# A change to a kernel

A Trainium2 kernel in raw Bass. Each change is traced through the code before it is run; then its result is given, and at the end why.

## The kernel

This version passes the check below. Parts that the changes do not touch are left out, as marked.

~~~python
# ... lines 1 to 3 stand in the diff
F32 = mybir.dt.float32
I32 = mybir.dt.int32
BF16 = mybir.dt.bfloat16
ALU = mybir.AluOpType
ACT = mybir.ActivationFunctionType
AX = mybir.AxisListType
P = 128
G = 4
RING = 4
# ... lines 13 to 17 left out
PASSES_MAX = 4096
# ... lines 19 to 21 left out
BATCH = 3
TINY = 1e-30
RMAX = bass.bass_isa.ReduceOp.max
PAD_DST = 1 << 20
AHEAD = 5
# ... lines 27 to 32 stand in the diff
    counted = rounds is None
    if counted:
        rounds = (count - head - tail) // unroll
# ... lines 36 to 46 left out
    if counted:
        for i in range(head + rounds * unroll, count + last):
# ... lines 49 to 66 left out
def gnn_moe_kernel(nc, E, x, x_turned, src_cols, dst_cols, dst_flat, dst_last, W, a_src, a_dst, gate_w, gate_b, w1, b1, w2, b2, gamma, beta, out):
    N, D = out.shape
    HEADS, DH = a_src.shape
    EXPERTS, _, F = w1.shape
    TOP = 2
    NT = -(-N // P)
    REST = N - (NT - 1) * P
    KD = D // P
    FC = F // P
    ROW = D + HEADS
    CHUNKS = -(-E // P)
    GROUPS = -(-CHUNKS // G)
    assert GROUPS * G * P > E
    TILE_SPAN = 1 << (NT - 1).bit_length()
    assert GROUPS * RING * TILE_SPAN < 1 << 24
# ... lines 82 to 87 stand in the diff
    TILES = HEAD + -(-(MOST - HEAD) // DR) * DR
    assert N * TOP // P > HEAD
    z_table = nc.dram_tensor("z_table", [NT * P, ROW], F32).ap()
# ... lines 91 to 94 left out
    def sem(name):
        return nc.alloc_semaphore(name=name)
    def sb(ctx, name, shape, dt=F32):
        return ctx.enter_context(nc.sbuf_tensor(name, shape, dt))
    def ps(ctx, name, shape=(P, 512)):
        return ctx.enter_context(nc.psum_tensor(name, list(shape), F32))
    def over(ap, shape):
        return ap.to_broadcast(shape)
    with whole:
        xs = sb(whole, "xs", [P, NT, D])
# ... lines 105 to 113 left out
        ones = sb(attention, "ones", [P, P])
        iota_p = sb(attention, "iota_p", [P, 1])
        iota_f = sb(attention, "iota_f", [P, 512])
        gate_row = sb(attention, "gate_row", [P, EXPERTS])
# ... lines 118 to 120 left out
        acc = sb(attention, "acc", [P, NT, ROW])
# ... lines 122 to 125 left out
        gate = sb(attention, "gate", [P, KD, EXPERTS])
        logits = sb(attention, "logits", [P, NT, EXPERTS])
# ... lines 128 to 137 left out
        npass_i = sb(graph, "npass_i", [P, 1], I32)
# ... lines 139 to 149 left out
            def step(instruction):
                count[0] += 1
                instruction.then_inc(semaphore, 1)
                eng.wait_ge(semaphore, base + count[0])
# ... lines 154 to 168 left out
        a_last_f = sem("a_last_f"); a_last_ps = sem("a_last_ps"); a_ge = sem("a_ge"); a_cnt = sem("a_cnt")
        a_stats = sem("a_stats"); a_var = sem("a_var"); a_root = sem("a_root"); a_waug = sem("a_waug")
        a_z_ps = sem("a_z_ps")
        a_spread = sem("a_spread"); a_all = sem("a_all"); a_passes = sem("a_passes")
        a_mod = sem("a_mod"); a_mod_saved = sem("a_mod_saved")
        a_z = sem("a_z"); a_store = [sem(f"a_store{i}") for i in range(ZR)]
        with ExitStack() as ctx:
            stats = sb(ctx, "stats_a", [P, NT, 6])
# ... lines 177 to 182 left out
            wprod = sb(ctx, "wprod", [P, 2, KD, D])
            last_i = sb(ctx, "last_i", [1, FULL], I32)
            last_f = sb(ctx, "last_f", [1, FULL])
# ... lines 186 to 192 stand in the diff
            spread_all = sb(ctx, "spread_all", [P, 2, 2 * HEADS])
            npass_f = sb(ctx, "npass_f", [P, 2])
            z_out = sb(ctx, "z_out", [P, ZR, D + 2 * HEADS])
            psA = [ps(ctx, f"psA{i}") for i in range(3)]
            psZ = [ps(ctx, f"psZa{i}") for i in range(4)]
            psW = ps(ctx, "psWa")
# ... lines 199 to 202 left out
            def _(sp):
                sp.dma_start(wcat[:, :, 0:D], W).then_inc(a_w, 16)
                def load_rows(part):
                    at = slice(part * PART, min((part + 1) * PART, NT))
                    if part:
                        sp.dma_start(xs[:, at, :], x[:, at, :]).then_inc(a_x[part], 16)
                    else:
                        for i, landed in enumerate(a_piece):
                            piece = slice(i * PIECE, (i + 1) * PIECE)
                            sp.dma_start(xs[:, piece, :], x[:, piece, :]).then_inc(landed, 16)
                def load_turned(i):
                    at = slice(i * PIECE, min((i + 1) * PIECE, NT))
                    sp.dma_start(acc[:, at, 0:D], x_turned[:, at, :]).then_inc(a_xT[i], 16)
# ... lines 216 to 222 left out
                for to, r in ((gate_row[:, :], gate_b), (affine[:, 0:D], gamma), (affine[:, D:2 * D], beta)):
                    sp.dma_start(to, over(r.unsqueeze(0), [P, to.shape[-1]])).then_inc(a_late, 16)
                sp.dma_start(gate[:, :, :], gate_w.rearrange("(c p) e -> p c e", p=P)).then_inc(a_late, 16)
# ... lines 226 to 247 left out
            def _(act):
                for i, r in enumerate((a_src, a_dst)):
                    act.dma_start(rows_bc[:, i * D:(i + 1) * D], over(r.rearrange("h d -> (h d)").unsqueeze(0), [P, D])).then_inc(a_rows, 16)
# ... lines 251 to 264 left out
                def copy_z(t, s, r):
# ... lines 266 to 272 left out
                    nc.scalar.activation(z_out[:, s % ZR, :], psZ[s % 4][:, 0:D + 2 * HEADS], ACT.Copy,
                                         scale=rstd[:, bass.ds(t, 1)]).then_inc(a_z, 1)
                pipeline(act, NT, PART, PART, [(next_root, 0), (copy_z, 0), (zero_sums, 0)], tail=PART + 1)
            @block.gpsimd
            def _(pool):
# ... lines 278 to 320 left out
            def _(dve):
# ... lines 322 to 338 left out
                def tile_stats(t, s, r):
                    nc.vector.bn_stats(stats[:, bass.ds(t, 1), :].rearrange("p o s -> p (o s)"),
                                       xs[:, bass.ds(t, 1), :].rearrange("p o c -> p (o c)")).then_inc(a_stats, 1)
# ... lines 342 to 377 left out
                SH = 2 * HEADS
                def find_spread(i, lo, hi):
                    per_head = esed[:, lo:hi, 0:HEADS].rearrange("p t h -> p h t")
# ... lines 381 to 383 left out
                def aside(t, s, r):
# ... lines 385 to 389 left out
                    if t == TABLES:
                        dve.wait_ge(a_last, 16)
                        nc.vector.tensor_copy(last_f[:, :], last_i[:, :]).then_inc(a_last_f, 1)
                        step(nc.vector.tensor_scalar(thr[:, 0:1], iota_p[:, :], float(P), float(P), ALU.mult, ALU.add))
                    if t == TABLES + 3:
                        dve.wait_ge(a_last_ps, 1)
# ... lines 396 to 405 stand in the diff
                                                            in1=iota_f[0:1, 0:VISITS], op0=ALU.mult, op1=ALU.add))
                        step(nc.vector.tensor_scalar(visit_slot[:, :], visit_group[:, :], RING - 1, None, ALU.bitwise_and))
                        step(nc.vector.tensor_copy(visit_word[:, :], visit_slot[:, :]))
                        step(nc.vector.scalar_tensor_tensor(out=visit_word[:, MSG_TO_ACC:VISITS], in0=visit_tile[:, 0:VISITS - MSG_TO_ACC],
                                                            scalar=float(RING), in1=visit_slot[:, MSG_TO_ACC:VISITS], op0=ALU.mult, op1=ALU.add))
                        step(nc.vector.scalar_tensor_tensor(out=visit_word[:, 0:VISITS - SOON], in0=visit_group[:, SOON:VISITS],
                                                            scalar=float(RING * TILE_SPAN), in1=visit_word[:, 0:VISITS - SOON], op0=ALU.mult, op1=ALU.add))
                        step(nc.vector.memset(group_free[:, 0:RING], 0))
                        step(nc.vector.tensor_tensor(group_free[:, RING - 1:GROUPS + 1], psA[2][0:1, 0:GROUPS - RING + 2],
# ... lines 415 to 422 left out
                dve.wait_ge(a_all, 2)
                step(nc.vector.tensor_tensor(spread_all[:, 0, :], spread_all[:, 0, :], spread_all[:, 1, :], ALU.max))
# ... lines 425 to 431 stand in the diff
            @block.tensor
            def _(pe):
                pe.wait_ge(a_const, 5)
                pe.wait_ge(a_waug, 2)
                for c in range(KD):
                    summed = nc.tensor.matmul(psW[:, 0:D + 2 * HEADS], ones[:, :], wcat[:, c, :], start=c == 0, stop=c == KD - 1)
                summed.then_inc(a_sums, 1)
                def aside(t, s, r):
                    if not isinstance(t, int):
                        return
                    if t == TABLES + 1:
                        pe.wait_ge(a_last_f, 1)
                        nc.tensor.matmul(psA[0][:, 0:FULL], ones[0:1, :], last_f[0:1, :], start=True, stop=True).then_inc(a_last_ps, 1)
                    if t == TABLES + 4:
# ... lines 446 to 451 stand in the diff
                    if s == 0:
                        pe.wait_ge(a_turned, r + 1)
                    if not early(t, 4):
                        pe.wait_ge(a_z, t - 3)
                    for c in range(KD):
                        last = nc.tensor.matmul(psZ[s % 4][:, 0:D + 2 * HEADS], acc[:, t, c * P:(c + 1) * P],
                                                centred[:, c, :], start=c == 0, stop=c == KD - 1)
                    last.then_inc(a_z_ps, 1)
# ... lines 460 to 467 left out
        b_pstep = sem("b_pstep"); b_nodes = sem("b_nodes")
        b_group = sem("b_group")
        PAIRED, PAIRS = ROWS // 2, -(-GROUPS // 2)
        b_dst = [sem(f"b_dst{i}") for i in range(PAIRED)]; b_rows = sem("b_rows")
# ... lines 472 to 502 stand in the diff
        MR = 4
        with ExitStack() as ctx:
# ... lines 505 to 507 left out
            decided = sb(ctx, "decided", [P, NT, HEADS])
            pass_tmp = sb(ctx, "pass_tmp", [P, NT, HEADS])
            passes_left = sb(ctx, "passes_left", [P, 32])
            rden_b = pass_tmp
            ring = sb(ctx, "ring", [P, RING, G, ROW])
            es_edge = sb(ctx, "es_edge", [P, 4, G, HEADS])
            S = sb(ctx, "S", [P, MR, G, P])
            ST = sb(ctx, "ST", [P, MR, G * P], BF16)
            dst_bc = sb(ctx, "dst_bc", [P, ROWS, G * P], BF16)
            dest_sum = sb(ctx, "dest_sum", [P, 4, G, SH])
            earg = sb(ctx, "earg", [P, 4, 3, G * HEADS])
            msg = sb(ctx, "msg", [P, MR, G, ROW])
# ... lines 520 to 527 stand in the diff
            xnT = sb(ctx, "xnTb", [P, XN, D])
            def dest_of(s):
                return psE[s // BANKED][:, (s % BANKED) * G * THIRDS * SH:(s % BANKED + 1) * G * THIRDS * SH]
            block = ctx.enter_context(nc.Block())
            @block.sync
            def _(sp):
                npass = sp.value_load(npass_i[0:1, 0:1], min_val=1, max_val=PASSES_MAX)
                with sp.Fori(0, npass) as k:
                    def uses(s):
                        return len(range(s, GROUPS, RING))
                    def relay(g, s, r):
                        sp.wait_ge(b_landed[s], 16 * G * (k * uses(s) + r + 1))
                        sp.nop().then_inc(b_group, 1)
                    def load_pair(g, at):
                        sp.dma_start(dst_bc[:, 2 * at:2 * at + 2, :].rearrange("p o f -> p (o f)"),
                                     over(dst_rows[bass.ds(g * (G * P), 2 * G * P)].unsqueeze(0), [P, 2 * G * P])).then_inc(b_dst[at], 16)
                    def replace_pair(g, at):
                        done = sp.value_load(group_free[0:1, g + 1 - ROWS + RING:g + 2 - ROWS + RING], min_val=1, max_val=VISITS)
                        sp.wait_ge(b_ST, done)
                        load_pair(g, at)
                    def relay_pair(at, r):
                        sp.wait_ge(b_dst[at], 16 * (r + 1))
                        sp.nop().then_inc(b_rows, 1)
# ... lines 551 to 559 left out
                        if g % 2 and g // 2 + PAIRED < PAIRS:
                            replace_pair(g + ROWS - 1, g // 2 % PAIRED)
                    for at in range(PAIRED):
# ... lines 563 to 569 stand in the diff
                    sp.wait_ge(b_over, 4 * k + 4)
                    sp.sem_inc(apart, 1)
                    sp.sem_clear(range(b_pstep.num, b_saved[-1].num + 1))
                    sp.sem_inc(b_go, 1)
            @block.gpsimd
            def _(pool):
                npass = pool.value_load(npass_i[0:1, 0:1], min_val=1, max_val=PASSES_MAX)
                with pool.Fori(0, npass) as k:
                    def gather(g, s, r):
                        done = pool.value_load(group_free[0:1, bass.ds(g, 1)], min_val=0, max_val=VISITS)
                        pool.wait_ge(b_msg, done + 1)
# ... lines 581 to 591 left out
            def _(dve):
# ... lines 593 to 596 left out
                with dve.Fori(0, npass) as k:
                    dve.sem_inc(b_msg, 1)
                    made = [0]
                    def pass_step(instruction):
                        made[0] += 1
                        instruction.then_inc(b_pstep, 1)
                        dve.wait_ge(b_pstep, made[0])
                    den = acc[:, :, D:ROW]
                    pass_step(nc.vector.tensor_scalar(decided[:, :, :], den, DECIDED, None, ALU.is_ge))
                    pass_step(nc.vector.tensor_tensor(pass_tmp[:, :, :], esed[:, :, HEADS:SH],
                                                      over(level[:, :].unsqueeze(1), [P, NT, HEADS]), ALU.add))
                    pass_step(nc.vector.scalar_tensor_tensor(out=pass_tmp[:, :, :], in0=pass_tmp[:, :, :], scalar=SLOPE,
                                                             in1=pass_tmp[:, :, :], op0=ALU.mult, op1=ALU.max))
                    pass_step(nc.vector.scalar_tensor_tensor(out=nodes[:, :, HEADS:SH], in0=decided[:, :, :], scalar=FAR,
                                                             in1=pass_tmp[:, :, :], op0=ALU.mult, op1=ALU.add))
                    pass_step(nc.vector.tensor_copy(node_thirds[:, :, 0, :], nodes[:, :, :]))
                    pass_step(nc.vector.tensor_tensor(nodes_rest[:, :, :], nodes[:, :, :], node_thirds[:, :, 0, :], ALU.subtract))
                    pass_step(nc.vector.tensor_copy(node_thirds[:, :, 1, :], nodes_rest[:, :, :]))
                    pass_step(nc.vector.tensor_tensor(node_thirds[:, :, 2, :], nodes_rest[:, :, :], node_thirds[:, :, 1, :], ALU.subtract))
# ... lines 616 to 625 stand in the diff
                    dve.sem_inc(apart, 1)
                    def make_ST(v, s, r):
                        if early(v, SOON):
# ... lines 629 to 632 left out
                        dve.wait_ge(b_rows, (group >> 1) + 1)
                        if not early(v, MR):
                            dve.wait_ge(b_dest, v - MR + 1)
                        nc.vector.tensor_scalar(ST[:, s % MR, :], dst_bc[:, bass.ds(slot, 1), :].rearrange("p o f -> p (o f)"), iota_p[:, 0:1], None, ALU.is_equal).then_inc(b_ST, 1)
                    def one_hot(v, s, r):
                        dve.wait_ge(b_p, v + 1)
                        if not early(v, MR):
                            dve.wait_ge(b_sum, v - MR + 1)
                        nc.vector.tensor_tensor(S[:, s % MR, :, :], over(iota_f[:, 0:P].unsqueeze(1), [P, G, P]),
                                                over(psP[s % 2][:, G * HEADS:G * HEADS + G].unsqueeze(2), [P, G, P]), ALU.is_equal).then_inc(b_S, 1)
                    def e_sum(v, s, r):
                        dve.wait_ge(b_dest, min(v + BANKED - s % BANKED, VISITS))
                        nc.vector.tensor_reduce(dest_sum[:, s % 4, :, :], dest_of(s).rearrange("p (g k c) -> p g c k", g=G, k=THIRDS),
                                                AX.X, ALU.add).then_inc(b_estep, 1)
                    def e_add(v, s, r):
                        dve.wait_ge(b_es, v + 1)
                        dve.wait_ge(b_estep, 4 * v + 1)
                        nc.vector.tensor_tensor(earg[:, s % 4, 0, :].rearrange("p (g h) -> p g h", g=G),
                                                es_edge[:, s % 4, :, :], dest_sum[:, s % 4, :, 0:HEADS], ALU.add).then_inc(b_estep, 1)
                    def e_lrelu(v, s, r):
                        dve.wait_ge(b_estep, 4 * v + 2)
                        nc.vector.scalar_tensor_tensor(out=earg[:, s % 4, 1, :], in0=earg[:, s % 4, 0, :], scalar=SLOPE,
                                                       in1=earg[:, s % 4, 0, :], op0=ALU.mult, op1=ALU.max).then_inc(b_estep, 1)
                    def e_shift(v, s, r):
                        dve.wait_ge(b_estep, 4 * v + 3)
                        nc.vector.tensor_tensor(earg[:, s % 4, 2, :].rearrange("p (g h) -> p g h", g=G),
                                                earg[:, s % 4, 1, :].rearrange("p (g h) -> p g h", g=G),
                                                dest_sum[:, s % 4, :, HEADS:SH], ALU.subtract).then_inc(b_estep, 1)
                    def e_clamp(v, s, r):
                        dve.wait_ge(b_estep, 4 * v + 4)
                        nc.vector.tensor_scalar(earg[:, s % 4, 0, :], earg[:, s % 4, 2, :], 0.0, None, ALU.min).then_inc(b_arg, 1)
                    settled = [0]
                    def fin_step(instruction):
                        settled[0] += 1
                        instruction.then_inc(b_fstep, 1)
                        dve.wait_ge(b_fstep, settled[0])
                    def finish(i):
# ... lines 670 to 699 stand in the diff
                                                                        op0=ALU.mult, op1=ALU.mult))
                                dve.sem_inc(b_ready, 1)
# ... lines 702 to 708 stand in the diff
                    def message(v, s, r):
                        slot = word[0] & (RING - 1)
                        dve.wait_ge(b_p, v + 1)
                        nc.vector.tensor_tensor(msg[:, s % MR, :, 0:D].rearrange("p g (h d) -> p g h d", h=HEADS),
                                                ring[:, bass.ds(slot, 1), :, 0:D].rearrange("p o g (h d) -> p (o g) h d", h=HEADS),
                                                over(psP[s % 2][:, 0:G * HEADS].rearrange("p (g h) -> p g h", g=G).unsqueeze(3),
                                                     [P, G, HEADS, DH]), ALU.mult).then_inc(b_msg, 1)
                    def accumulate(v, s, r):
                        if isinstance(v, int) and v + MSG_TO_ACC >= VISITS:
                            tile = dve.value_load(visit_tile[0:1, v:v + 1], min_val=0, max_val=NT - 1)
                        else:
                            tile = ((word[0] >> (RING.bit_length() - 1)) & (TILE_SPAN - 1)).with_bounds(min_val=0, max_val=NT - 1)
# ... lines 721 to 726 stand in the diff
                                                       (accumulate, AHEAD + 1 + MSG_TO_ACC), (e_shift, AHEAD), (one_hot, AHEAD + 1),
                                                       (e_clamp, AHEAD), (message, AHEAD + 1), (finish, None)], steps=FINISH)
                    dve.wait_ge(b_acc, VISITS)
                    dve.wait_ge(b_log, NT)
# ... lines 731 to 733 left out
            def _(act):
                npass = act.value_load(npass_i[0:1, 0:1], min_val=1, max_val=PASSES_MAX)
                with act.Fori(0, npass) as k:
                    held = []
                    def locate(v, s, r):
                        group = held.pop(0)
                        if not early(v, 2):
                            act.wait_ge(b_msg, v)
                        nc.scalar.activation(psP[s % 2][:, G * HEADS:G * HEADS + G], dst_col[:, bass.ds(group * G, G)], ACT.Identity,
                                             bias=visit_base[:, v:v + 1])
                    def open_group(v, s, r):
                        group = act.value_load(visit_group[0:1, v:v + 1], min_val=0, max_val=GROUPS - 1)
                        held.append(group)
                        slot = group & (RING - 1)
                        act.wait_ge(b_group, group + 1)
                        if not early(v, 4):
                            act.wait_ge(b_arg, v - 3)
                        nc.scalar.copy(es_edge[:, s % 4, :, :],
                                       ring[:, bass.ds(slot, 1), :, D:ROW].rearrange("p o g h -> p (o g) h")).then_inc(b_es, 1)
                    def exponent(v, s, r):
                        act.wait_ge(b_arg, v + 1)
                        if not early(v, MR):
                            act.wait_ge(b_sum, v - MR + 1)
                        nc.scalar.activation(msg[:, s % MR, :, D:ROW], earg[:, s % 4, 0, :].rearrange("p (g h) -> p g h", g=G),
# ... lines 758 to 773 stand in the diff
                        if i in NORMED:
                            t, p = NORMED[i]
                            act.wait_ge(b_ready, p + 1)
                            if t >= XN:
                                act.wait_ge(b_xT_ps, t - XN + 1)
                                act.wait_ge(b_saved[t % XN], 16 * (t // XN))
                            nc.scalar.activation(xn[:, t % XN, :], xs[:, t, :], ACT.Identity, bias=shift[:, t:t + 1], scale=rstd[:, t:t + 1]).then_inc(b_xn, 1)
                        if i - 1 in NORMED:
                            t, _ = NORMED[i - 1]
                            act.wait_ge(b_xn, t + 1)
                            act.dma_start(norm_rows[t * P:(t + 1) * P, :], xn[:, t % XN, :]).then_inc(b_saved[t % XN], 16)
                        if i - 3 in NORMED:
                            t, _ = NORMED[i - 3]
                            act.wait_ge(b_xT_ps, t + 1)
                            if t >= XN:
                                act.wait_ge(b_log_ps, t - XN + 1)
                            nc.scalar.copy(xnT[:, t % XN, :], psT[:, 0:D]).then_inc(b_xT, 1)
                    written_out(VISITS, SR, [(open_group, AHEAD + 2), (locate, AHEAD + 3), (exponent, AHEAD + 3), (finish, None)], steps=FINISH)
# ... lines 792 to 794 left out
            def _(pe):
                npass = pe.value_load(npass_i[0:1, 0:1], min_val=1, max_val=PASSES_MAX)
                with pe.Fori(0, npass) as k:
                    pe.wait_ge(b_nodes, 1)
                    pe.sem_inc(apart, 1)
                    def destination(v, s, r):
                        tile = pe.value_load(visit_tile[0:1, v:v + 1], min_val=0, max_val=NT - 1)
                        pe.wait_ge(b_ST, v + 1)
                        if s % BANKED == 0 and not early(v, SR):
                            pe.wait_ge(b_arg, v - SR + BANKED)
                        for c in range(G):
                            last = nc.tensor.matmul(dest_of(s)[:, c * THIRDS * SH:(c + 1) * THIRDS * SH], ST[:, s % MR, c * P:(c + 1) * P],
                                                    node_thirds[:, bass.ds(tile, 1), :, :].rearrange("p o k c -> p (o k c)"),
                                                    start=True, stop=True)
                        last.then_inc(b_dest, 1)
                    def weigh(v, s, r):
                        pe.wait_ge(b_msg, v + 2)
                        pe.wait_ge(b_S, v + 1)
                        if not early(v, 2):
                            pe.wait_ge(b_acc, v - 1)
                        for c in range(G):
                            last = nc.tensor.matmul(psM[s % 2][:, 0:ROW], S[:, s % MR, c, :], msg[:, s % MR, c, :],
                                                    start=c == 0, stop=c == G - 1)
                        last.then_inc(b_sum, 1)
                    def finish(i):
# ... lines 820 to 836 stand in the diff
                    written_out(VISITS, SR, [(destination, 0), (weigh, AHEAD + 1), (finish, None)], steps=FINISH)
                    pe.sem_inc(b_over, 1)
# ... lines 839 to 846 left out
        with ExitStack() as ctx:
# ... lines 848 to 872 left out
            psT = [ps(ctx, f"psTc{i}") for i in range(2)]
            psL = [ps(ctx, f"psLc{i}") for i in range(2)]
# ... lines 875 to 879 left out
            def _(sp):
# ... lines 881 to 883 left out
            def _(pool):
                for n, (k, lo, hi) in enumerate(LISTS):
# ... lines 886 to 888 left out
                    nc.gpsimd.tensor_tensor(high[:, n % LR, 0:hi - lo, 0, :], high[:, n % LR, 0:hi - lo, 2, :],
                                            over(tile_h[:, lo:hi].unsqueeze(2), [P, hi - lo, TILES]), ALU.mult).then_inc(c_by_tile, 1)
            @block.scalar
            def _(act):
                act.wait_ge(c_gap, 1)
                nc.scalar.activation(gap[:, 1, :], gap[:, 0, :], ACT.Exp).then_inc(c_exp, 1)
                for n, (k, lo, hi) in enumerate(LISTS):
# ... lines 896 to 898 left out
                    nc.scalar.activation(high[:, n % LR, 0:hi - lo, 1, :], high[:, n % LR, 0:hi - lo, 2, :], ACT.Copy,
                                         scale=iota_p[:, 0:1]).then_inc(c_by_part, 1)
            @block.tensor
            def _(pe):
# ... lines 903 to 911 left out
                for n, (k, lo, hi) in enumerate(LISTS):
# ... lines 913 to 925 left out
                    for t in range(1 + rounds * 4, hi - lo):
                        last = place(t)
                    last.then_inc(c_listed, 1)
            @block.vector
            def _(dve):
# ... lines 931 to 1026 left out
        with ExitStack() as ctx:
# ... lines 1028 to 1040 left out
            def _(sp):
# ... lines 1042 to 1050 left out
            def _(pool):
# ... lines 1052 to 1070 left out
            def _(pe):
                def transpose(j, s, r):
# ... lines 1073 to 1075 left out
                    for c in range(KD):
                        last = nc.tensor.transpose(psX[s % 2][:, c * P:(c + 1) * P], rows_sb[:, s, c * P:(c + 1) * P], ident[:, :])
                    last.then_inc(d_xT_ps, 1)
                def up(j, s, r):
# ... lines 1080 to 1083 left out
                    for f in range(FC):
                        for c in range(KD):
                            last = nc.tensor.matmul(psH[s % 2][:, f * P:(f + 1) * P], w1_sb[:, s % 2, c, f * P:(f + 1) * P],
                                                    xT[:, s % 2, c, :], start=c == 0, stop=c == KD - 1)
                    last.then_inc(d_up, 1)
                def down(j, s, r):
# ... lines 1090 to 1093 left out
                    for f in range(FC):
                        w2_f = w_all[:, bass.ds(e, 1), KD * F + f * D:KD * F + (f + 1) * D].rearrange("p o f -> p (o f)")
                        last = nc.tensor.matmul(psY[s % 2][:, 0:D], hid[:, s % 2, f, :], w2_f, start=f == 0, stop=f == FC - 1)
# ... lines 1097 to 1099 left out
            def _(act):
# ... lines 1101 to 1110 left out
                def relu(j, s, r):
# ... lines 1112 to 1115 left out
                    for f in range(FC):
                        last = nc.scalar.activation(hid[:, s % 2, f, :], psH[s % 2][:, f * P:(f + 1) * P], ACT.Relu,
# ... lines 1118 to 1121 left out
            def _(dve):
# ... lines 1123 to 1143 left out
                def add_beta(j, s, r):
                    if isinstance(j, int):
                        lo, hi = NT * j // HEAD, NT * (j + 1) // HEAD
# ... lines 1147 to 1149 left out
        ER, DG = 16, 8
# ... lines 1151 to 1154 left out
        with ExitStack() as ctx:
# ... lines 1156 to 1161 left out
            def _(act):
# ... lines 1163 to 1175 left out
            def _(pe):
                def combine(t, s, r):
# ... lines 1178 to 1183 left out
                    for k in range(TOP):
                        last = nc.tensor.matmul(psS[s % DG][:, 0:D], diag[:, s % DG, k, :], got[:, s, k, :], start=k == 0, stop=k == TOP - 1)
# ... lines 1186 to 1189 left out
            def _(dve):
# ... lines 1191 to 1200 left out
                def scale(t, s, r):
# ... lines 1202 to 1208 left out
            def _(pool):
# ... lines 1210 to 1219 left out
            def _(sp):
# ... lines 1221 to 1242 left out
def kernel(**inputs):
# ... lines 1244 to 1249 left out
    tiles, blocks = -(-n // P), -(-(-(-edges // P)) // P)
# ... lines 1251 to 1270 left out
    for name, a in laid.items():
        a = _np.ascontiguousarray(a)
        arrays[f"in_{name}_dram"] = a
        args.append(nc.dram_tensor(f"in_{name}_dram", a.shape, _mybir.dt.from_np(a.dtype), kind="ExternalInput").ap())
# ... lines 1275 to 1278 left out
~~~

## The check

Each version is built for the chip and then run in the instruction-level simulator with its race detector on. The run must end, and the outputs must be finite and agree with the reference within bounds. A version can fail by a data race, a semaphore race, a deadlock, NaN or inf, wrong values, a read of memory that it has not written, or a refusal by the build. The simulator fills memory that was never written with NaN and refuses most reads of bytes that still belong to an earlier tile.

## Change 1, to the kernel above

~~~diff
--- before.py
+++ after.py
@@ -1,3 +1,4 @@
+import math
 from contextlib import ExitStack
 import concourse.bass as bass
 from concourse import mybir
@@ -27,6 +28,8 @@
 BANKED = 4
 ZR = 12
 SOON = AHEAD + 1
+SLACK = 4
+LADDER = 4
 def pipeline(eng, count, unroll, head, stages, tail=0, rounds=None):
     last = max(lag for _, lag in stages)
     head = -(-head // unroll) * unroll
@@ -82,6 +85,8 @@
     FULL = E // (G * P)
     VISITS = FULL + NT
     BLOCKS = -(-CHUNKS // P)
+    PACE = VISITS / NT
+    DUE = [min(VISITS, math.ceil((t + 1) * PACE + SLACK)) for t in range(NT)]
     FULL_CHUNKS = E // P
     DR, HEAD = 4, 12
     MOST = (N * TOP + EXPERTS * (P - 1)) // P
@@ -186,7 +191,8 @@
             iota_i = sb(ctx, "iota_i", [P, 512], I32)
             iota_pi = sb(ctx, "iota_pi", [P, 1], I32)
             below = sb(ctx, "below", [P, 3, 512])
-            thr = sb(ctx, "thr", [P, 4])
+            thr = sb(ctx, "thr", [P, 5])
+            late = sb(ctx, "late", [P, 1])
             rows_bc = sb(ctx, "rows_bc", [P, 2 * D])
             visit_slot = sb(ctx, "visit_slot", [1, VISITS], I32)
             spread = sb(ctx, "spread", [P, 2, 3 * HEADS])
@@ -396,10 +402,13 @@
                         step(nc.vector.tensor_scalar(below[:, 2, 0:FULL], psA[0][:, 0:FULL], thr[:, 0:1], None, ALU.is_lt))
                         step(nc.vector.tensor_reduce(thr[:, 1:2], below[:, 2, 0:FULL], AX.X, ALU.add))
                         step(nc.vector.scalar_tensor_tensor(out=thr[:, 2:3], in0=iota_p[:, :], scalar=1.0, in1=thr[:, 1:2], op0=ALU.add, op1=ALU.add))
+                        step(nc.vector.tensor_scalar(thr[:, 3:4], iota_p[:, :], PACE, PACE + SLACK, ALU.mult, ALU.add))
+                        step(nc.vector.tensor_tensor(thr[:, 4:5], thr[:, 2:3], thr[:, 3:4], ALU.is_gt))
                         nc.vector.tensor_scalar(below[:, 0, 0:VISITS], iota_f[:, 0:VISITS], thr[:, 2:3], None, ALU.is_ge).then_inc(a_ge, 1)
                         nc.vector.tensor_scalar(below[:, 1, 0:GROUPS], iota_f[:, 0:GROUPS], thr[:, 1:2], None, ALU.is_gt).then_inc(a_ge, 1)
                     if t == TABLES + 6:
-                        dve.wait_ge(a_cnt, 2)
+                        dve.wait_ge(a_cnt, 3)
+                        step(nc.vector.tensor_scalar(late[:, :], psA[0][:, 0:1], 1.0, None, ALU.min))
                         step(nc.vector.tensor_scalar(visit_base[:, :], psA[1][:, 0:VISITS], -float(P), None, ALU.mult))
                         step(nc.vector.tensor_copy(visit_tile[:, :], psA[1][0:1, 0:VISITS]))
                         step(nc.vector.scalar_tensor_tensor(out=visit_group[:, :], in0=psA[1][0:1, 0:VISITS], scalar=-1.0,
@@ -425,7 +434,8 @@
                 step(nc.vector.tensor_tensor(spread[:, 0, 0:HEADS], spread_all[:, 0, 0:HEADS], spread_all[:, 0, HEADS:SH], ALU.add))
                 step(nc.vector.tensor_reduce(npass_f[:, 0:1], spread[:, 0, 0:HEADS], AX.X, ALU.max))
                 step(nc.vector.tensor_scalar(npass_f[:, 1:2], npass_f[:, 0:1], 1.0 / LEVEL, 1.0, ALU.mult, ALU.add))
-                nc.vector.tensor_scalar(npass_i[:, :], npass_f[:, 1:2], float(PASSES_MAX), None, ALU.min).then_inc(a_passes, 1)
+                nc.vector.scalar_tensor_tensor(out=npass_i[:, :], in0=npass_f[:, 1:2], scalar=float(PASSES_MAX - 1), in1=late[:, :],
+                                               op0=ALU.min, op1=ALU.add).then_inc(a_passes, 1)
                 step(nc.vector.tensor_copy(level[:, :], spread_all[:, 0, 0:HEADS]))
                 dve.wait_ge(a_late, 16 * 4)
                 dve.wait_ge(a_passes, 1)
@@ -446,6 +456,7 @@
                         pe.wait_ge(a_ge, 2)
                         nc.tensor.matmul(psA[1][:, 0:VISITS], ones[0:NT, :], below[0:NT, 0, 0:VISITS], start=True, stop=True).then_inc(a_cnt, 1)
                         nc.tensor.matmul(psA[2][:, 0:GROUPS], ones[0:NT, :], below[0:NT, 1, 0:GROUPS], start=True, stop=True).then_inc(a_cnt, 1)
+                        nc.tensor.matmul(psA[0][:, 0:1], ones[0:NT, :], thr[0:NT, 4:5], start=True, stop=True).then_inc(a_cnt, 1)
                 def project(t, s, r):
                     if early(t, 1):
                         pe.wait_ge(a_centred, KD)
@@ -472,31 +483,31 @@
         b_S = sem("b_S"); b_ST = sem("b_ST")
         b_dest = sem("b_dest"); b_estep = sem("b_estep"); b_arg = sem("b_arg"); b_p = sem("b_p")
         b_msg = sem("b_msg"); b_sum = sem("b_sum"); b_acc = sem("b_acc"); b_es = sem("b_es")
-        b_fstep = sem("b_fstep"); b_rden = sem("b_rden"); b_scaled = sem("b_scaled"); b_added = sem("b_added")
+        b_fstep = sem("b_fstep"); b_reset = sem("b_reset"); b_rden = sem("b_rden"); b_scaled = sem("b_scaled"); b_added = sem("b_added")
         b_stats = sem("b_stats"); b_var = sem("b_var")
         b_root = sem("b_root"); b_ready = sem("b_ready"); b_xn = sem("b_xn"); b_xT_ps = sem("b_xT_ps"); b_xT = sem("b_xT")
         b_log_ps = sem("b_log_ps"); b_log = sem("b_log"); b_saved = [sem(f"b_saved{i}") for i in range(4)]
-        BATCHES = [range(t, t + BATCH) for t in range(0, NT - NT % BATCH - BATCH, BATCH)]
-        BATCHES.append(range(BATCHES[-1].stop, NT))
+        ENDS = [*range(BATCH, NT - 3, BATCH), NT - 2, NT - 1, NT]
+        BATCHES = [range(lo, hi) for lo, hi in zip([0] + ENDS, ENDS)]
         NB = len(BATCHES)
-        SPANS = [(n, n + 1) for n in range(0, NB - 2, 2)] + [(n,) for n in range(NB - 2, NB)]
+        SPANS = [(n, n + 1) for n in range(0, NB - 5, 2)]
+        SPANS += [(n,) for n in range(SPANS[-1][-1] + 1, NB)]
         SUMMED = AHEAD + 2 + MSG_TO_ACC
-        CLOSES = [FULL + tiles.stop - 1 + SUMMED for tiles in BATCHES]
-        WEIGHED = {CLOSES[n] + 3 + max(min(i, 2), 1) - 1: [] for n in range(NB) for i in range(BATCH)}
-        for n in range(NB - 1):
-            for i, t in enumerate(BATCHES[n]):
-                WEIGHED[CLOSES[n] + 3 + max(i, 1) - 1].append(t)
+        CLOSES = [DUE[tiles.stop - 1] - 1 + SUMMED for tiles in BATCHES]
+        WEIGHED = {CLOSES[n] + 3 + 2 * i: (t, n) for n in range(NB) for i, t in enumerate(BATCHES[n])}
+        assert len(WEIGHED) == NT
+        ADDED = [CLOSES[n] + 2 * len(BATCHES[n]) for n in range(NB)]
         NORMED = {}
         for p, batches in enumerate(SPANS):
             for t in range(BATCHES[batches[0]].start, BATCHES[batches[-1]].stop):
-                NORMED[max([CLOSES[batches[-1]] + 8] + [at + 1 for at in NORMED])] = (t, p)
+                NORMED[max([ADDED[batches[-1]] + 5] + [at + LADDER for at in NORMED])] = (t, p)
         FINISH = max(NORMED) + 6
         XN = 4
         SH = 2 * HEADS
-        PER_PASS = (b_pstep, b_nodes, b_group, *b_dst, b_rows, b_S, b_ST, b_dest, b_estep, b_arg, b_p, b_msg, b_sum, b_acc, b_es, b_fstep, b_rden,
+        PER_PASS = (b_pstep, b_nodes, b_group, *b_dst, b_rows, b_S, b_ST, b_dest, b_estep, b_arg, b_p, b_msg, b_sum, b_acc, b_es, b_fstep, b_reset, b_rden,
                     b_scaled, b_added, b_stats, b_var, b_root, b_ready, b_xn, b_xT_ps, b_xT, b_log_ps, b_log, *b_saved)
         assert sorted(one.num for one in PER_PASS) == list(range(b_pstep.num, b_saved[-1].num + 1))
-        PASS_STEPS = 12
+        PASS_STEPS = 11
         THIRDS = 3
         FIN_STEPS = 2 * NB + (BULK + 1) * len(SPANS)
         SR = 8
@@ -520,8 +531,9 @@
             psE = [ps(ctx, f"psEb{i}") for i in range(SR // BANKED)]
             psM = [ps(ctx, f"psMb{i}") for i in range(2)]
             psP = [ps(ctx, f"psPb{i}") for i in range(2)]
+            psW = ps(ctx, "psWb")
             psT = ps(ctx, "psTb")
-            psL = ps(ctx, "psLb")
+            psL = psT[:, D:D + EXPERTS]
             stats = sb(ctx, "stats_b", [P, NT, 6])
             shift = sb(ctx, "shift_b", [P, NT])
             xn = sb(ctx, "xnb", [P, XN, D])
@@ -563,7 +575,7 @@
                         sp.wait_ge(b_dst[at], 16 * len(range(at, PAIRS, PAIRED)))
                     for done, total in ((b_group, GROUPS), (b_rows, PAIRS), (b_S, VISITS), (b_ST, VISITS), (b_dest, VISITS), (b_estep, 4 * VISITS),
                                         (b_arg, VISITS), (b_p, VISITS), (b_msg, VISITS + 1), (b_sum, VISITS), (b_acc, VISITS), (b_es, VISITS),
-                                        (b_fstep, FIN_STEPS), (b_rden, NB), (b_scaled, NT), (b_added, NB), (b_stats, NT), (b_var, len(SPANS)),
+                                        (b_fstep, FIN_STEPS), (b_reset, NT), (b_rden, NB), (b_scaled, NT), (b_added, NT), (b_stats, NT), (b_var, len(SPANS)),
                                         (b_root, len(SPANS)), (b_ready, len(SPANS)), (b_xn, NT), (b_xT_ps, NT), (b_xT, NT), (b_log_ps, NT), (b_log, NT),
                                         *((b_saved[i], 16 * len(range(i, NT, XN))) for i in range(XN)), (b_pstep, PASS_STEPS), (b_nodes, 1)):
                         sp.wait_ge(done, total)
@@ -616,10 +628,6 @@
                     pass_step(nc.vector.tensor_scalar(level[:, :], level[:, :], LEVEL, None, ALU.subtract))
                     pass_step(nc.vector.tensor_scalar(passes_left[:, 0:1], passes_left[:, 0:1], 1.0, None, ALU.subtract))
                     pass_step(nc.vector.tensor_scalar(passes_left[:, 1:2], passes_left[:, 0:1], 0.0, None, ALU.is_equal))
-                    pass_step(nc.vector.tensor_scalar(passes_left[:, 2:3], passes_left[:, 1:2], -1.0, 1.0, ALU.mult, ALU.add))
-                    for h in range(HEADS):
-                        nc.vector.tensor_tensor(acc[:, :, h * DH:(h + 1) * DH], acc[:, :, h * DH:(h + 1) * DH],
-                                                       over(decided[:, :, h:h + 1], [P, NT, DH]), ALU.mult)
                     assert made[0] == PASS_STEPS
                     nc.vector.tensor_tensor(den, den, decided[:, :, :], ALU.mult).then_inc(b_nodes, 1)
                     dve.wait_ge(b_nodes, 1)
@@ -670,30 +678,22 @@
                         for n, tiles in enumerate(BATCHES):
                             at = slice(tiles.start, tiles.stop)
                             if i == CLOSES[n]:
-                                dve.wait_ge(b_acc, FULL + tiles.stop)
+                                dve.wait_ge(b_acc, DUE[tiles.stop - 1])
                                 fin_step(nc.vector.tensor_scalar(rden_b[:, at, :], acc[:, at, D:ROW], TINY, None, ALU.max))
                                 fin_step(nc.vector.reciprocal(rden_b[:, at, :], rden_b[:, at, :]))
-                                nc.vector.tensor_scalar(rden_b[:, at, :], rden_b[:, at, :], passes_left[:, 1:2], passes_left[:, 2:3],
-                                                        ALU.mult, ALU.add).then_inc(b_rden, 1)
-                                if n == NB - 1:
-                                    dve.wait_ge(b_rden, NB)
-                                    for t in tiles:
-                                        sums = acc[:, t, 0:D].rearrange("p (h d) -> p h d", h=HEADS)
-                                        nc.vector.tensor_tensor(sums, sums, over(rden_b[:, t, :].unsqueeze(2), [P, HEADS, DH]), ALU.mult).then_inc(b_scaled, 1)
-                            if i == CLOSES[n] + 3:
-                                dve.wait_ge(b_scaled, tiles.stop)
-                                nc.vector.scalar_tensor_tensor(out=xs[:, at, :], in0=acc[:, at, 0:D], scalar=passes_left[:, 1:2], in1=xs[:, at, :],
-                                                               op0=ALU.mult, op1=ALU.add).then_inc(b_added, 1)
-                            if i == CLOSES[n] + 3:
-                                dve.wait_ge(b_added, n + 1)
-                                for t in tiles:
-                                    nc.vector.bn_stats(stats[:, t, :], xs[:, t, :]).then_inc(b_stats, 1)
+                                nc.vector.tensor_scalar(rden_b[:, at, :], rden_b[:, at, :], passes_left[:, 1:2], None, ALU.mult).then_inc(b_rden, 1)
+                        if i + 1 in WEIGHED:
+                            t, _ = WEIGHED[i + 1]
+                            dve.wait_ge(b_scaled, t + 1)
+                            nc.vector.tensor_tensor(xs[:, t, :], psW[:, 0:D], xs[:, t, :], ALU.add).then_inc(b_added, 1)
+                            dve.wait_ge(b_added, t + 1)
+                            nc.vector.bn_stats(stats[:, t, :], xs[:, t, :]).then_inc(b_stats, 1)
                         for p, batches in enumerate(SPANS):
                             at = slice(BATCHES[batches[0]].start, BATCHES[batches[-1]].stop)
-                            if i == CLOSES[batches[-1]] + 3:
+                            if i == ADDED[batches[-1]]:
                                 dve.wait_ge(b_stats, at.stop)
                                 bulk_rstd(fin_step, stats, at, b_var)
-                            if i == CLOSES[batches[-1]] + 5:
+                            if i == ADDED[batches[-1]] + 2:
                                 dve.wait_ge(b_root, p + 1)
                                 fin_step(nc.vector.reciprocal(rstd[:, at], rstd[:, at]))
                                 fin_step(nc.vector.scalar_tensor_tensor(out=shift[:, at], in0=mean[:, at], scalar=-1.0, in1=rstd[:, at],
@@ -702,7 +702,7 @@
                         if i - 2 in NORMED:
                             t, _ = NORMED[i - 2]
                             dve.wait_ge(b_log_ps, t + 1)
-                            nc.vector.tensor_tensor(logits[:, t, :], psL[:, 0:EXPERTS], gate_row[:, :], ALU.add).then_inc(b_log, 1)
+                            nc.vector.tensor_tensor(logits[:, t, :], psL, gate_row[:, :], ALU.add).then_inc(b_log, 1)
                     word = [None]
                     def look_up(v, s, r):
                         word[0] = dve.value_load(visit_word[0:1, v:v + 1], min_val=0, max_val=GROUPS * RING * TILE_SPAN - 1)
@@ -721,6 +721,7 @@
                         dve.wait_ge(b_sum, v + 1)
                         if not early(v, 1):
                             dve.wait_ge(b_acc, v)
+                        dve.wait_ge(b_reset, min(v, NT - 1) + 1)
                         at = acc[:, bass.ds(tile, 1), :].rearrange("p o c -> p (o c)")
                         nc.vector.tensor_tensor(at, at, psM[s % 2][:, 0:ROW], ALU.add).then_inc(b_acc, 1)
                     written_out(VISITS, SR, [(e_sum, AHEAD), (look_up, AHEAD + 1), (e_add, AHEAD), (make_ST, 0), (e_lrelu, AHEAD),
@@ -758,16 +759,23 @@
                                              ACT.Exp)
                         nc.scalar.activation(psP[s % 2][:, 0:G * HEADS], earg[:, s % 4, 0, :], ACT.Exp).then_inc(b_p, 1)
                     def finish(i):
-                        for t in WEIGHED.get(i, ()):
-                            n = t // BATCH
-                            if t == BATCHES[n].start:
-                                act.wait_ge(b_rden, n + 1)
+                        if i < NT:
+                            act.wait_ge(b_nodes, 1)
                             for h in range(HEADS):
-                                sums = acc[:, t, h * DH:(h + 1) * DH]
-                                last = nc.scalar.activation(sums, sums, ACT.Copy, scale=rden_b[:, t, h:h + 1])
+                                sums = acc[:, i, h * DH:(h + 1) * DH]
+                                last = nc.scalar.activation(sums, sums, ACT.Copy, scale=decided[:, i, h:h + 1])
+                            last.then_inc(b_reset, 1)
+                        if i in WEIGHED:
+                            t, n = WEIGHED[i]
+                            act.wait_ge(b_rden, n + 1)
+                            if t:
+                                act.wait_ge(b_added, t)
+                            for h in range(HEADS):
+                                last = nc.scalar.activation(psW[:, h * DH:(h + 1) * DH], acc[:, t, h * DH:(h + 1) * DH], ACT.Copy,
+                                                            scale=rden_b[:, t, h:h + 1])
                             last.then_inc(b_scaled, 1)
                         for p, batches in enumerate(SPANS):
-                            if i == CLOSES[batches[-1]] + 6:
+                            if i == ADDED[batches[-1]] + 3:
                                 at = slice(BATCHES[batches[0]].start, BATCHES[batches[-1]].stop)
                                 act.wait_ge(b_var, p + 1)
                                 nc.scalar.activation(rstd[:, at], ln_tmp[:, 0, at], ACT.Sqrt, bias=eps_col[:, 0:1]).then_inc(b_root, 1)
@@ -820,17 +828,15 @@
                         if i in NORMED:
                             t, _ = NORMED[i]
                             pe.wait_ge(b_xT, t + 1)
-                            if t:
-                                pe.wait_ge(b_log, t)
                             for c in range(KD):
-                                last = nc.tensor.matmul(psL[:, 0:EXPERTS], xnT[:, t % XN, c * P:(c + 1) * P], gate[:, c, :],
+                                last = nc.tensor.matmul(psL, xnT[:, t % XN, c * P:(c + 1) * P], gate[:, c, :],
                                                         start=c == 0, stop=c == KD - 1)
                             last.then_inc(b_log_ps, 1)
                         if i + 1 in NORMED:
                             t, _ = NORMED[i + 1]
                             pe.wait_ge(b_xn, t + 1)
                             if t:
-                                pe.wait_ge(b_xT, t)
+                                pe.wait_ge(b_log, t)
                             for c in range(KD):
                                 last = nc.tensor.transpose(psT[:, c * P:(c + 1) * P], xn[:, t % XN, c * P:(c + 1) * P], ident[:, :])
                             last.then_inc(b_xT_ps, 1)
~~~

### Trace

1. Hunks in order.
- `math`, `SLACK`, `LADDER`, `PACE`, `DUE` are compile-time schedule numbers.
- Phase A: `thr` grows to 5 columns, `late` [P,1] is new, a third matmul goes into `psA[0][:, 0:1]`, `a_cnt` reaches 3, and `npass_i` gains `late`.
- Phase B tables: `b_reset`, `ENDS`, `BATCHES`, `SPANS`, `CLOSES`, `WEIGHED`, `ADDED`, `NORMED`; `PASS_STEPS` 11.
- PSUM: `psW` is new, and `psL` becomes columns D: of `psT`.
- SP end-of-pass totals change. The DVE reset of `acc` is removed. DVE `finish` adds from `psW`. `accumulate` waits on `b_reset`. ACT `finish` resets and weighs. PE `finish` swaps its waits.

2. Is `thr[:, 4:5]` complete when PE reads it? Both new writes go through `step`, which waits for each, and PE waits `a_ge` 2, incremented later. K is `0:NT`, output [P,1]. `psA[0]` was last read by the `below[:, 2]` step, also completed. DVE reads `psA[0]` after `a_cnt` 3. No same-bank overlap.

3. `late` is written by a step before `npass_i` reads it. The `scalar_tensor_tensor` has SBUF inputs only, and min(…, 4095)+1 stays within `PASSES_MAX`. `late` and `thr` add only a few bytes per partition.

4. Does `DUE` bound a tile's last visit? `thr[:, 2:3]` is the exclusive end of tile p's visits, since `visit_tile` counts ends at or below v. With `late` 0, end ≤ (p+1)·PACE+4 ≤ `DUE[p]`. For the last tile the end is FULL+NT = VISITS. With `late` 1 the extra pass adds vanishing weights, but DVE could still write `acc[:, t]` while ACT weighs it. That needs a cumulative edge count several groups of 512 ahead of proportional. The input distribution is not printed; a roughly uniform one stays well within SLACK.

5. PSUM count: psE 2 + psM 2 + psP 2 + psW 1 + psT 1 = 8 banks. `psL` needs D+EXPERTS ≤ 512; `psZ` already holds D+2·HEADS. Sizes are not printed, and D=256 fits easily.

6. Sharing the `psT` bank. Order for tile t: PE transpose (`b_xn` t+1, `b_log` t), ACT copy (`b_xT_ps` t+1), PE logits (`b_xT` t+1), DVE add (`b_log_ps` t+1). Does dropping `b_xT` t before the transpose matter? PE itself waited `b_xT` t before logits of t-1, so it is covered. The Trainium skill's PSUM page says `start` clears the written bits of the bank's touched quadrants, not data. Nothing else accumulates there between logits c=0 and the last c, so this closes.

7. Reset moved to ACT. `decided` is complete before `b_nodes`, and ACT waits `b_nodes` 1. ACT touches `acc[:, i, 0:D]`; DVE's `den` product uses D:ROW and has completed. Accumulate v waits `b_reset` min(v,NT-1)+1. Visit 0 uses tile 0 and waits 1; visit 10 uses a tile ≤ 10 and waits 11; the last waits NT. Every tile has at least one visit, so tile(v) ≤ v. By the last visit DVE has seen NT, so the next pass's write to `decided` follows every reset read.

8. Weighing. DVE step C waits `b_acc` DUE; the accumulate of DUE-1 sits at step DUE-1+AHEAD+1+MSG_TO_ACC = C-1, already issued. ACT step C+3 waits `b_rden` n+1. Its exponent there is visit C-5, needing the DVE clamp at step C, and stages precede `finish`. It can proceed: DVE step C waits for no ACT work later than the exponent of step C+2.

9. `psW` handshake. ACT writes for t after `b_added` t; DVE reads after `b_scaled` t+1; bank accesses alternate. DVE does this at W-1, ACT at W. ACT's pre-finish work at W needs DVE clamp W-3, and its `b_added` wait needs DVE step Wprev-1 ≤ W-2, whose one_hot needs the ACT exponent of step W, issued before `finish(W)`. No cycle if keys rise with t.

10. Do keys rise? Within a batch they step by 2. Interior batches of 3 use C+3, C+5, C+7, and the next C is about 3·PACE later. At the end, `ENDS` gives a batch of 2, 3 or 4 tiles, then singles. With PACE 5 a batch of 2 or 3 ends at C+7 at most, before C+8. A batch of 4 (NT divisible by 3) would end at C+9, after C+8, and would stall. The last two singles need `DUE[NT-2]` < VISITS, so PACE ≥ 5; otherwise `assert len(WEIGHED) == NT` stops the build. N and E are not printed, so these two stay open.

11. Statistics. `ADDED` = C+2·len is the DVE step of the batch's last add (W-1), and the WEIGHED block precedes the SPANS block. Root: ACT ADDED+3, DVE waits at ADDED+2. Norm: ACT ≥ ADDED+5 waits `b_ready` from ADDED+2. LADDER 4 puts DVE's logits at key+2, before the next transpose at key+3, which waits on it. The ACT copy at key+3 needs PE key-1.

12. Totals. One `pass_step` left, so 11. `b_fstep`: 2 per batch plus the span steps, unchanged in form. `b_added` is NT, one per tile, and `b_reset` is NT. `b_reset` is allocated between `b_fstep` and `b_rden`, inside the cleared range, and in `PER_PASS`. SP waits `b_over` 4k+4 before clearing, so ACT's `b_nodes` waits are past.

13. Values. The weight is 1/den on the last pass and 0 otherwise; 1e30·0 = 0, so `xs` is unchanged until the last pass. Multiplication by `passes_left` 0 or 1 matches the removed form. ACT writes `psW` in fp32, and DVE takes one PSUM input.

14. Forecast. The riskiest access is the ACT read of `acc[:, t]` against DVE accumulates, closed by `dve.wait_ge(b_acc, DUE[tiles.stop - 1])` before `b_rden` while `late` is 0. What remains depends on unseen sizes: the assertion, key order in a batch of four, or a late input. No fault is certain from the printed lines, so a pass is expected.

Verdict before the run: it passes the check (chance of passing: 75 in 100).

### Result

The version passed the check.

## Why change 1 passed

A near version deadlocked:

~~~text
DeadlockException: Deadlock detected!
simulate(): machine quiescent with 9 timeline(s) still parked — deadlock:
  Core 0: ACT waits for DVE, DVE waits for ACT.
  The program has branches, so an instruction said to be still to come may never run.
  Core 0: ACT is stuck at I-46935 (Activation, kernel.py:773): b_added (Sem130) is 0 and must be >= 1. DVE I-18383 (TensorTensor, kernel.py:687) would add 1, but comes 20 instructions after I-18330, where DVE is stuck; 48 more instructions would add to it.
[cut]
~~~

From that version to this one (the hunks that bear on the fault; 2 others are left out):

~~~diff
--- before.py
+++ after.py
@@ -495,10 +495,11 @@
         SUMMED = AHEAD + 2 + MSG_TO_ACC
         CLOSES = [DUE[tiles.stop - 1] - 1 + SUMMED for tiles in BATCHES]
-        WEIGHED = {CLOSES[n] + 3 + i: (t, n) for n in range(NB) for i, t in enumerate(BATCHES[n])}
+        WEIGHED = {CLOSES[n] + 3 + 2 * i: (t, n) for n in range(NB) for i, t in enumerate(BATCHES[n])}
         assert len(WEIGHED) == NT
+        ADDED = [CLOSES[n] + 2 * len(BATCHES[n]) for n in range(NB)]
         NORMED = {}
         for p, batches in enumerate(SPANS):
             for t in range(BATCHES[batches[0]].start, BATCHES[batches[-1]].stop):
-                NORMED[max([CLOSES[batches[-1]] + len(BATCHES[batches[-1]]) + 7] + [at + LADDER for at in NORMED])] = (t, p)
+                NORMED[max([ADDED[batches[-1]] + 5] + [at + LADDER for at in NORMED])] = (t, p)
         FINISH = max(NORMED) + 6
         XN = 4
@@ -682,6 +683,6 @@
                                 fin_step(nc.vector.reciprocal(rden_b[:, at, :], rden_b[:, at, :]))
                                 nc.vector.tensor_scalar(rden_b[:, at, :], rden_b[:, at, :], passes_left[:, 1:2], None, ALU.mult).then_inc(b_rden, 1)
-                        if i in WEIGHED:
-                            t, _ = WEIGHED[i]
+                        if i + 1 in WEIGHED:
+                            t, _ = WEIGHED[i + 1]
                             dve.wait_ge(b_scaled, t + 1)
                             nc.vector.tensor_tensor(xs[:, t, :], psW[:, 0:D], xs[:, t, :], ALU.add).then_inc(b_added, 1)
~~~

The tightest place is the two-way handoff through `psW`. ACT writes tile t at its step W after `act.wait_ge(b_added, t)`, and DVE adds it after `dve.wait_ge(b_scaled, t + 1)`.

In any DVE step j, `one_hot` and `message` come before `finish`. They handle visit j-6 and wait on `b_p`, which ACT's `exponent` supplies at ACT step j+2.

In the near version tiles of a batch had consecutive keys and DVE added at step W. That add needed the exponent of ACT step W+2. ACT was already held in `finish(W+1)`, waiting for the same add, so the cycle closed. The message shows this: ACT at the `b_added` wait, value 0, needing 1, which is tile 1 waiting for tile 0's add. DVE is parked 20 instructions before that add; the printed part does not name its wait.

Now `WEIGHED` spaces keys by `2 * i`, and DVE adds under `if i + 1 in WEIGHED`, at W-1. The add needs ACT's exponent of step W+1, while ACT's next `b_added` wait is at W+2 or later. By these lags either edit alone would break this cycle (not run). The rule comes from the code: each engine runs its stages in written order.

On a chip. No chip run of this version is shown, and a pass in the simulator leaves that open.

The trace in hindsight. Step 9 decided it: it placed the `b_added` wait against the `one_hot` lag and found the needed exponent issued before `finish(W)`. Its bound `≤ W-2` is loose; inside a batch the add is at W-3 and needs ACT step W-1.

The pass settles, for these sizes, the doubts of step 10 (assertion and key order) and the bank width in step 5; whether a batch of four occurs at these sizes is not shown. Step 4 rested on a guess about the inputs. The race it named for `late` = 1 stands in the passing code: `DUE` no longer bounds a tile's last visit there, and this result does not show that case was run.

To carry over. When a two-way semaphore handoff is put into software-pipelined streams, write for each wait which step of the other engine supplies it, including the waits of stages issued earlier in the same step. Then check that the other engine reaches that step before its own wait in the return direction.
